# A change to a kernel

A Trainium2 kernel in raw Bass. Each change is traced through the code before it is run; then its result is given, and at the end why.

## The kernel

This version passes the check below. Parts that the changes do not touch are left out, as marked.

~~~python
from contextlib import ExitStack
import concourse.bass as bass
from concourse import mybir
F32 = mybir.dt.float32
I32 = mybir.dt.int32
U32 = mybir.dt.uint32
BF16 = mybir.dt.bfloat16
ALU = mybir.AluOpType
ACT = mybir.ActivationFunctionType
AX = mybir.AxisListType
ds = bass.ds
P = 128
EPS = 1e-5
DT_MID, DT_HALF = (0.1 + 0.001) / 2.0, (0.1 - 0.001) / 2.0
SHARP = 0.5
A_HALF = 5.0
DA_HALF = 8.0
NORM_MAX = 20.0
NORM2_SURE = 399.9
SEG = 10
# ... lines 21 to 25 left out
def model_kernel(nc, x, W_dt_t, b_dt, W_bc_t, A_log, D_param, gate_t, fc1_t, fc1_b, mult_t, fc2_t,
                 fc2_b, s_fc1_t, s_fc1_b, s_mult, s_fc2_t, s_fc2_b, out):
    NB, T, D = x.shape
    N = A_log.shape[1]
    E, F = mult_t.shape[1], mult_t.shape[0]
    FS = s_mult.shape[0]
    TOK = NB * T
    TILES = TOK // P
    KD = D // P
# ... lines 35 to 39 left out
    NORMS = -(-T // SEG)
    Q = 32
# ... lines 42 to 47 left out
    x_skip = nc.dram_tensor("x_skip", (TOK, D), F32, kind="Internal").ap()
    x_mid = nc.dram_tensor("x_mid", (TOK, D), F32, kind="Internal").ap()
# ... lines 50 to 52 left out
    with ExitStack() as ctx:
        def sb(name, shape, dt=F32):
            return ctx.enter_context(nc.sbuf_tensor(name, shape, dt))
# ... lines 56 to 61 left out
        def settle(eng):
            eng.sem_inc(passed, 1)
        def wait(eng, signal, count):
            if not isinstance(count, int) or count > 0:
                eng.wait_ge(signal, count)
# ... lines 67 to 94 left out
        bank = ctx.enter_context(nc.psum_tensor("bank", [P, 8, 512], F32))
# ... lines 96 to 102 left out
        ident = sb("ident", [P, P])
        ones = sb("ones", [P, P])
# ... lines 105 to 108 left out
        KS = FS // P
        GN = GT * P
        G1 = 10
        def shared_expert(phase_sb, weights, g0, n, to, summed_up=None):
            sh = Memory()
            def sb(name, shape):
                return phase_sb(f"{name}_from{g0}", shape)
# ... lines 116 to 129 left out
            def load_xm(sp, j, s):
                if not isinstance(j, int) or j > 1:
                    sp.wait_ge(stored[s], (j - s) * 8)
                sp.dma_start(xm[s][:], group_rows(x_mid, j + g0)).then_inc(xm_loaded[s], 16)
            def store(sp, j, s):
                if summed_up is None:
                    sp.wait_ge(acc_made, 2 * (j + 1))
                else:
                    summed_up(sp, j)
                sp.dma_start(group_rows(to, j + g0), xm[s][:]).then_inc(stored[s], 16)
# ... lines 140 to 150 left out
            def products(pe, weights_ready):
                def turn(j, s):
                    pe.wait_ge(xa_loaded[s], (j - s) * 8 + 16)
                    wait(pe, xaT_made, j)
                    for k in range(KD):
                        for i in range(GT):
                            last = pe.transpose(bank[:, 4 + k, i * P:(i + 1) * P], xa[s][:, i, k * P:(k + 1) * P],
                                                ident[:])
                    last.then_inc(xa_turned, 1)
# ... lines 160 to 185 left out
                def body(j, s):
                    if not isinstance(j, int) or j + 1 < n:
                        turn(j + 1, 1 - s)
                    fc1(j, s)
                    if not isinstance(j, int) or j > 0:
                        fc2(j - 1, 1 - s)
                pairwise(pe, n, body)
                fc2(n - 1, (n - 1) % 2)
            def copy_xT(act, j, s):
                act.wait_ge(xa_turned, j + 1)
                wait(act, x_done, KS * (j - 1))
                act.activation(xaT[s][:], bank[:, 4:6, :], ACT.Copy).then_inc(xaT_made, 1)
            def gelus(act, j, s):
                for i in range(KS):
# ... lines 200 to 203 left out
                    act.activation(sgel[i % 2][:], bank[:, 2 * (i % 2), :], ACT.Gelu,
                                   bias=sb1[:, KS + i:KS + i + 1]).then_inc(gelu_made, 1)
            def glu_part(dve, j, s, i):
# ... lines 207 to 211 left out
                dve.scalar_tensor_tensor(sglu[s][:, i, :], bank[:, 2 * (i % 2) + 1, :], sb1[:, i:i + 1],
                                         sgel[i % 2][:], ALU.add, ALU.mult).then_inc(glu_made, 1)
# ... lines 214 to 230 left out
        with ExitStack() as part:
            def sb(name, shape, dt=F32):
                return part.enter_context(nc.sbuf_tensor(name, shape, dt))
            a_neg = sb("a_neg", [P, KD, N])
            pick = sb("pick", [3 * Q, N, P], BF16)
            pick_c = sb("pick_c", [3 * Q, N], BF16)
            bc3 = sb("bc3", [3 * Q, TOK], BF16)
            c_tok = sb("c_tok", [P, TILES, N])
            iota_i = sb("iota_i", [P, E], I32)
            in_bounds = sb("in_bounds", [P, NORMS])
            tanh_bias = sb("tanh_bias", [P, 1])
            weights_part = ExitStack()
            def sb(name, shape, dt=F32):
                return weights_part.enter_context(nc.sbuf_tensor(name, shape, dt))
# ... lines 245 to 251 left out
            def sb(name, shape, dt=F32):
                return load_part.enter_context(nc.sbuf_tensor(name, shape, dt))
            CH = GT * P
# ... lines 255 to 276 left out
            with nc.Block() as block:
                @block.sync
                def _(sp):
# ... lines 280 to 288 left out
                    sp.dma_start(a_neg[:], A_log.rearrange("(k p) n -> p k n", p=P)).then_inc(c_loaded, 16)
                    def load(g, c):
                        sp.dma_start(xin[c][:], group_rows(x_rows, g)).then_inc(x_loaded[c], 16)
                    for c in range(4):
                        load(c, c)
                    def step(it, c, g):
                        sp.wait_ge(skip_made, g + 1)
                        sp.dma_start(group_rows(x_skip, g), xin[c][:]).then_inc(skip_stored[c], 16)
# ... lines 297 to 301 left out
                def _(pool):
                    pool.memset(wbc[:], 0.0).then_inc(c_made, 1)
                    pool.memset(ident[:], 0.0).then_inc(c_made, 1)
                    pool.memset(pick_f[:], 0.0).then_inc(c_made, 1)
                    pool.memset(ones[:], 1.0).then_inc(c_made, 1)
                    pool.memset(minus_half[:], -0.5).then_inc(c_made, 1)
                    pool.memset(half[:], 0.5).then_inc(c_made, 1)
                    pool.memset(tanh_bias[:], -DT_MID * SHARP / (DT_HALF + 1e-8)).then_inc(c_made, 1)
# ... lines 310 to 321 left out
                    pool.tensor_copy(pick_c[:], pick_f[:, N:2 * N]).then_inc(c_made, 1)
                    def rstds(g, s):
# ... lines 324 to 326 left out
                        pool.tensor_scalar(rstd[s][:], meanvar[s][:, :, 1], EPS, None, ALU.add).then_inc(eps_added, 1)
# ... lines 328 to 330 left out
                    def add_skip(g, c):
                        pool.wait_ge(dx_made, g + 1)
                        pool.tensor_tensor(xin[c][:], xin[c][:], dx[c % 2][:], ALU.add).then_inc(skip_made, 1)
                    def add_log(j, s):
# ... lines 335 to 338 left out
                        pool.tensor_tensor(dt_j, dt_j, mag[s][:], ALU.add).then_inc(sp_made, 1)
# ... lines 340 to 351 left out
                def _(dve):
# ... lines 353 to 391 left out
                    def parts(j, s):
                        dve.wait_ge(mid_made, j + 1)
                        dve.wait_ge(rest_made, j + 1)
                        here = ds(j * CH, CH)
                        dve.tensor_copy(bc3[0:Q, here], top[s][0:Q, :]).then_inc(parts_made, 1)
                        dve.tensor_copy(bc3[Q:2 * Q, here], mid[s][Q:2 * Q, :]).then_inc(parts_made, 1)
# ... lines 398 to 428 left out
                def _(pe):
                    pe.wait_ge(c_made, 16)
                    pe.wait_ge(c_loaded, 160)
                    def turn(g, s):
                        pe.wait_ge(xn_made, g + 1)
                        wait(pe, xT_written, g)
                        for k in range(KD):
                            for i in range(GT):
                                last = pe.transpose(bank[:, 5 + k, i * P:(i + 1) * P], xn[s][:, i, k * P:(k + 1) * P],
                                                    ident[:])
                        last.then_inc(xn_turned, 1)
                    def project(j, s):
                        here = ds(j * CH, CH)
                        pe.wait_ge(xT_written, j + 1)
                        wait(pe, mag_made, j - 1)
                        for e in range(KD):
                            for k in range(KD):
                                pe.matmul(bank[:, 2 * s + e, :], wdt[:, k, e * P:(e + 1) * P],
                                          xT[:, k, here], start=(k == 0), stop=(k == KD - 1))
                        wait(pe, rest_made, j)
                        for k in range(KD):
                            last = pe.matmul(bank[0:3 * Q, 4, :], wbc[:, k, :], xT[:, k, here],
                                             start=(k == 0), stop=(k == KD - 1))
                        last.then_inc(projected, 1)
                    def turn_c(j):
                        pe.wait_ge(parts_made, 3 * (j + 1))
                        pe.wait_ge(c_kept, j + 1)
                        for i in range(GT):
                            last = pe.matmul(bank[:, 7, i * N:(i + 1) * N], bc3[:, ds(j * CH + i * P, P)],
                                             pick_c[:], start=True, stop=True)
                        last.then_inc(c_turned, 1)
                    def step(it, c, g):
                        s = c % 2
                        turn(g, s)
# ... lines 463 to 471 left out
                def _(act):
                    act.wait_ge(c_loaded, 160)
                    act.activation(a_neg[:], a_neg[:], ACT.Tanh, scale=SHARP / (A_HALF + 1e-8)).then_inc(c_a, 1)
                    act.wait_ge(c_a, 1)
                    act.activation(a_neg[:], a_neg[:], ACT.Exp, scale=A_HALF / SHARP).then_inc(c_a, 1)
                    act.wait_ge(c_a, 2)
                    act.mul(a_neg[:], a_neg[:], -SHARP / (DA_HALF + 1e-8)).then_inc(c_a, 1)
                    act.wait_ge(c_a, 3)
                    act.preload_act_table_set("natural_log_exp_and_others")
                    def copy_xT(g):
                        act.wait_ge(xn_turned, g + 1)
                        act.activation(xT[:, :, ds(g * CH, CH)], bank[:, 5:7, :], ACT.Copy).then_inc(xT_written, 1)
                    def logs(j, s):
                        act.wait_ge(projected, j + 1)
                        wait(act, parts_made, 3 * (j - 1))
                        act.activation(top[s][:], bank[0:3 * Q, 4, :], ACT.Copy).then_inc(top_made, 1)
                        act.wait_ge(pos_made, j + 1)
                        wait(act, sp_made, j - 1)
                        settle(act)
                        for e in range(KD):
                            last = act.activation(mag[s][:, e, :], bank[:, 2 * s + e, :], ACT.Abs, bias=bdt[:, e:e + 1])
                        last.then_inc(mag_made, 1)
                        act.wait_ge(mag_made, j + 1)
                        act.activation(mag[s][:], mag[s][:], ACT.Exp, scale=-1.0).then_inc(e_made, 1)
                        act.wait_ge(e_made, j + 1)
                        act.activation(mag[s][:], mag[s][:], ACT.Ln, bias=one_col[:, 0:1]).then_inc(l_made, 1)
                        act.wait_ge(rest_made, j + 1)
                        act.activation(mid[s][:], rest[s][:], ACT.Copy).then_inc(mid_made, 1)
                    def step(it, c, g):
                        copy_xT(g)
                        if not isinstance(g, int) or g > 1:
                            logs(g - 2, c % 2)
                    steps(act, GROUPS, step, 4)
                    logs(GROUPS - 2, 0)
                    logs(GROUPS - 1, 1)
            load_part.close()
            end_phase()
            weights_part.close()
            gT = arena_x[:, :].rearrange("p (k b t) -> p k b t", k=KD, b=NB)
            dtT4 = arena_dt[:, :].rearrange("p (k b t) -> p k b t", k=KD, b=NB)
            bc3v = bc3[:, :].rearrange("r (b t) -> r b t", b=NB)
            fast_part = ExitStack()
            def sb(name, shape, dt=F32):
                return fast_part.enter_context(nc.sbuf_tensor(name, shape, dt))
# ... lines 516 to 527 stand in the diff
                sem("scanned"), sem("turned"), sem("y_added"), sem("sq_made"), sem("sq_summed"))
            norms_checked, bounds_clear, checked = sem("norms_checked"), sem("bounds_clear"), sem("checked")
# ... lines 530 to 709 stand in the diff
                    dve.wait_ge(checked, 2)
# ... lines 711 to 735 stand in the diff
            with nc.If(rescaled > 0):
                nc.all_engine_barrier()
                scan_part = ExitStack()
                def sb(name, shape, dt=F32):
                    return scan_part.enter_context(nc.sbuf_tensor(name, shape, dt))
                W = R * NB
                dA = [sb(f"dA{s}", [P, W * SEG]) for s in range(2)]
                u = sb("u", [P, W * SEG])
                h = sb("h", [P, W * SEG])
                hc = sb("hc", [P, W * SEG])
                t1 = sb("t1", [P, W])
                h0 = sb("h0", [P, W])
                sq = sb("sq", [P, W])
                h_last = sb("h_last", [P, W])
                norm2 = sb("norm2", [P, NB])
                norm = sb("norm", [P, NB])
                scale = sb("scale", [P, NB])
                z_made, tanh_z, dA_made, scanned = sems("z_made"), sems("tanh_z"), sems("dA_made"), sems("scanned")
                b_spread, c_spread, u_made, hc_made = sem("b_spread"), sem("c_spread"), sem("u_made"), sem("hc_made")
                decayed, h0_made, sq_made, sq_summed = sem("decayed"), sem("h0_made"), sem("sq_made"), sem("sq_summed")
                norm2_made, norm_made, eps_in, inv_made = sem("norm2_made"), sem("norm_made"), sem("eps_in"), sem("inv_made")
                scale_made, h0_in, dA_cut, y_made, last_kept = (sem("scale_made"), sem("h0_in"), sem("dA_cut"),
                                                                 sem("y_made"), sem("last_kept"))
                first_state, pick_made = sem("first_state"), sem("pick_made")
                pick_c_all = sb("pick_c_all", [3 * Q, N, P], BF16)
                def rows(buf, L):
                    return buf[:, 0:W * L].rearrange("p (k n b t) -> p k n b t", k=KD, n=N, b=NB)
                def flat_rows(buf, L):
                    return buf[:, 0:W * L].rearrange("p (r b t) -> p r b t", r=R, b=NB)
                HN = N // 2
                def spread(half_no, first_bank, L):
                    return bank[:, first_bank + half_no, 0:HN * NB * L].rearrange("p (n b t) -> p n b t", n=HN, b=NB)
                with nc.Block() as block:
                    def segments(eng, body):
                        def pair(it):
                            for s in range(2):
                                body(it, s, it * 2 + s, SEG)
                        rounds(eng, NSEG // 2, pair)
                        body(NSEG // 2, 0, NSEG, TAIL)
                    @block.gpsimd
                    def _(pool):
                        def body(it, s, seg, L):
                            wait(pool, scanned[s], it)
                            z = rows(dA[s], L)
                            for k in range(KD):
                                last = pool.tensor_tensor(
                                    z[:, k], dtT4[:, k, :, ds(seg * SEG, L)].unsqueeze(1).to_broadcast([P, N, NB, L]),
                                    a_neg[:, k, :].unsqueeze(2).unsqueeze(3).to_broadcast([P, N, NB, L]), ALU.mult)
                            last.then_inc(z_made[s], 1)
                            pool.wait_ge(norm2_made, seg + 1)
                            pool.tensor_tensor(norm[:], norm2[:], half[:, 0:NB], ALU.pow).then_inc(norm_made, 1)
                        segments(pool, body)
                    @block.scalar
                    def _(act):
                        act.preload_act_table_set("exp_and_others")
                        def body(it, s, seg, L):
                            z = dA[s][:, 0:W * L]
                            act.wait_ge(z_made[s], it + 1)
                            act.activation(z, z, ACT.Tanh).then_inc(tanh_z[s], 1)
                            act.wait_ge(tanh_z[s], it + 1)
                            act.activation(z, z, ACT.Exp, scale=DA_HALF / SHARP).then_inc(dA_made[s], 1)
                        segments(act, body)
                    @block.tensor
                    def _(pe):
                        def body(it, s, seg, L):
                            for half_no in range(2):
                                if half_no == 0:
                                    wait(pe, u_made, seg)
                                    settle(pe)
                                for n in range(HN):
                                    last = pe.matmul(spread(half_no, 0, L)[:, n], pick[:, half_no * HN + n, :],
                                                     bc3v[:, :, ds(seg * SEG, L)], start=True, stop=True)
                            last.then_inc(b_spread, 1)
                            for half_no in range(2):
                                if half_no == 0:
                                    wait(pe, hc_made, seg)
                                    settle(pe)
                                for n in range(HN):
                                    last = pe.matmul(spread(half_no, 2, L)[:, n], pick_c_all[:, half_no * HN + n, :],
                                                     bc3v[:, :, ds(seg * SEG, L)], start=True, stop=True)
                            last.then_inc(c_spread, 1)
                            pe.wait_ge(sq_made, seg + 1)
                            wait(pe, norm2_made, seg)
                            pe.matmul(bank[:, 4, 0:W], ones[:], sq[:], start=True, stop=True).then_inc(sq_summed, 1)
# ... lines 820 to 822 left out
                    def _(dve):
                        dve.tensor_copy(pick_c_all[:], pick_c[:].unsqueeze(2).to_broadcast([3 * Q, N, P]))\
# ... lines 825 to 827 left out
                        def body(it, s, seg, L):
                            at = ds(seg * SEG, L)
                            uu, cc = rows(u, L), rows(hc, L)
                            dve.wait_ge(b_spread, seg + 1)
                            for k in range(KD):
                                for half_no in range(2):
                                    n0 = half_no * HN
                                    last = dve.tensor_tensor(
                                        uu[:, k, n0:n0 + HN], gT[:, k, :, at].unsqueeze(1).to_broadcast([P, HN, NB, L]),
                                        spread(half_no, 0, L), ALU.mult)
                            last.then_inc(u_made, 1)
# ... lines 839 to 845 left out
                            dve.tensor_tensor(grid(t1), grid(h_last), d3[:, :, :, 0], ALU.mult).then_inc(decayed, 1)
                            dve.wait_ge(decayed, seg + 1)
                            dve.wait_ge(u_made, seg + 1)
                            dve.tensor_tensor(grid(h0), grid(t1), u3[:, :, :, 0], ALU.add).then_inc(h0_made, 1)
                            dve.memset(d3[:, :, :, 0], 0.0).then_inc(dA_cut, 1)
                            dve.wait_ge(h0_made, seg + 1)
                            dve.tensor_tensor(sq[:], h0[:], h0[:], ALU.mult).then_inc(sq_made, 1)
                            dve.wait_ge(sq_summed, seg + 1)
                            dve.tensor_reduce(norm2[:], bank[:, 4, 0:W].rearrange("p (r b) -> p b r", r=R), AX.X,
                                              ALU.add).then_inc(norm2_made, 1)
                            dve.wait_ge(norm_made, seg + 1)
                            dve.tensor_scalar(norm[:], norm[:], 1e-8, None, ALU.add).then_inc(eps_in, 1)
                            dve.wait_ge(eps_in, seg + 1)
                            dve.reciprocal(scale[:], norm[:]).then_inc(inv_made, 1)
                            dve.wait_ge(inv_made, seg + 1)
                            dve.tensor_scalar(scale[:], scale[:], NORM_MAX, 1.0, ALU.mult, ALU.min).then_inc(scale_made, 1)
                            dve.wait_ge(scale_made, seg + 1)
                            dve.tensor_tensor(u3[:, :, :, 0], grid(h0), scale[:].unsqueeze(1).to_broadcast([P, R, NB]),
                                              ALU.mult).then_inc(h0_in, 1)
                            dve.wait_ge(h0_in, seg + 1)
                            dve.wait_ge(dA_cut, seg + 1)
                            dve.tensor_tensor_scan(h[:, 0:W * L], dA[s][:, 0:W * L], u[:, 0:W * L], 0.0, ALU.mult,
                                                   ALU.add).then_inc(scanned[s], 1)
                            dve.wait_ge(scanned[s], it + 1)
# ... lines 870 to 888 left out
                def sb(name, shape, dt=F32):
                    return turn_part.enter_context(nc.sbuf_tensor(name, shape, dt))
# ... lines 891 to 895 left out
                with nc.Block() as block:
                    @block.sync
                    def _(sp):
                        def body(i):
                            wait(sp, x2_made, i)
                            sp.dma_start(xs[:], x_skip[ds(i * P, P), :]).then_inc(xs_loaded, 16)
                            sp.wait_ge(x2_made, i + 1)
                            sp.dma_start(x_mid[ds(i * P, P), :], x2[:]).then_inc(x2_stored, 16)
# ... lines 904 to 906 left out
                    def _(act):
                        def body(i):
                            wait(act, y_turned, i)
                            act.activation(ycp[:], xT[:, :, ds(i * P, P)], ACT.Copy).then_inc(y_copied, 1)
# ... lines 911 to 913 left out
                        def body(i):
                            pe.wait_ge(y_copied, i + 1)
                            wait(pe, x2_made, i)
                            for k in range(KD):
                                last = pe.transpose(bank[:, 0, k * P:(k + 1) * P], ycp[:, k, :], ident[:])
                            last.then_inc(y_turned, 1)
                        rounds(pe, TILES, body)
                    @block.vector
                    def _(dve):
                        def body(i):
                            dve.wait_ge(xs_loaded, 16 * (i + 1))
                            dve.wait_ge(y_turned, i + 1)
                            wait(dve, x2_stored, 16 * i)
                            dve.tensor_tensor(x2[:], xs[:], bank[:, 0, 0:D], ALU.add).then_inc(x2_made, 1)
# ... lines 928 to 930 left out
        with ExitStack() as part:
            def sb(name, shape, dt=F32):
                return part.enter_context(nc.sbuf_tensor(name, shape, dt))
# ... lines 934 to 942 left out
            def sb(name, shape, dt=F32):
                return route_part.enter_context(nc.sbuf_tensor(name, shape, dt))
# ... lines 945 to 968 left out
            with nc.Block() as block:
                @block.sync
                def _(sp):
                    sp.dma_start(gate[:], gate_t.rearrange("(k p) e -> p k e", p=P)).then_inc(gate_loaded, 16)
                    def store(g, s):
                        sp.wait_ge(xn2_made, g + 1)
                        sp.dma_start(group_rows(x_norm, g), xn2[s][:]).then_inc(xn2_stored[s], 16)
                    def body(it, c, g):
                        wait(sp, xn2_made, g - 3)
                        sp.dma_start(x2[c][:], group_rows(x_mid, g)).then_inc(x2_loaded[c], 16)
                        if not isinstance(g, int) or g > 1:
                            store(g - 2, c % 2)
# ... lines 981 to 985 left out
                def _(pool):
                    def keep(g, s):
                        pool.wait_ge(at_made, g + 1)
                        settle(pool)
                        here = ds(g * GT, GT)
                        pool.tensor_copy(all_logits[:, here, :], logit[s][:, :, 0:E])
                        pool.tensor_copy(all_best[:, here, :], best[s][:, :, 0:TOPK])
                        pool.tensor_copy(best_f[:, here, :], best_at[s][:, :, 0:TOPK]).then_inc(kept, 1)
                    def pair(it):
# ... lines 995 to 1013 left out
                def _(pe):
# ... lines 1015 to 1024 left out
                    def pair(it):
# ... lines 1026 to 1040 left out
                def _(act):
                    act.preload_act_table_set("exp_and_others")
                    def pair(it):
                        for s in range(2):
                            g = it * 2 + s
                            act.wait_ge(xn2_turned, g + 1)
                            wait(act, logit_done, g - 1)
                            act.activation(xn2T[s][:], bank[:, 2 * s:2 * s + 2, :].rearrange("p b (i t) -> p (b i) t", t=D),
                                           ACT.Copy).then_inc(xn2T_made, 1)
                    rounds(act, GROUPS // 2, pair)
                    act.wait_ge(shift_made, 2)
                    act.activation(shifted[:], shifted[:], ACT.Exp).then_inc(exp_made, 1)
                    act.activation(ek[:], ek[:], ACT.Exp).then_inc(exp_made, 1)
# ... lines 1054 to 1140 left out
            def sb(name, shape, dt=F32):
                return rank_part.enter_context(nc.sbuf_tensor(name, shape, dt))
# ... lines 1143 to 1158 left out
            before = sb("before", [P, P])
# ... lines 1160 to 1234 left out
            def sb(name, shape, dt=F32):
                return part.enter_context(nc.sbuf_tensor(name, shape, dt))
# ... lines 1237 to 1240 left out
            def sb(name, shape, dt=F32):
                return shared_part.enter_context(nc.sbuf_tensor(name, shape, dt))
# ... lines 1243 to 1258 left out
            with nc.Block() as block:
# ... lines 1260 to 1268 left out
                    def body(j, s):
                        sh.move(sp, j, s)
# ... lines 1271 to 1318 left out
                    def body(j, s):
                        if not isinstance(j, int) or j + 1 < G1:
                            sh.copy_xT(act, j + 1, 1 - s)
                        if not isinstance(j, int) or j < LOADS:
                            load_part(j)
                        sh.gelus(act, j, s)
# ... lines 1325 to 1327 left out
                def _(dve):
# ... lines 1329 to 1342 left out
                    def body(j, s):
                        sh.glus(dve, j, s)
                        if not isinstance(j, int) or j > 0:
                            sh.add_out(dve, j - 1, 1 - s)
                    pairwise(dve, G1, body)
                    dve.wait_ge(w_loaded, (4 * LOADS + 1) * 16)
                    for k in range(KD):
                        rows_k = w2[:, k, :].rearrange("p (e d) -> p e d", e=E)
                        dve.tensor_tensor(rows_k, rows_k, wmul[:, k, :].unsqueeze(2).to_broadcast([P, E, D]),
                                          ALU.mult).then_inc(w_scaled, 1)
# ... lines 1353 to 1356 left out
            def sb(name, shape, dt=F32):
                return exp_part.enter_context(nc.sbuf_tensor(name, shape, dt))
# ... lines 1359 to 1378 left out
            with nc.Block() as block:
# ... lines 1380 to 1384 left out
                def _(pool):
                    pool.wait_ge(ids_made, 3)
                    def gather(it, c, j):
                        wait(pool, xg_loaded[c], 16 * it)
                        pool.tensor_copy(rt[c][:], tokens[:, c % 2, ds(it * TR + c // 2, 1)]).then_inc(rt_made, 1)
# ... lines 1390 to 1395 left out
                    def scatter(it, c, j):
                        wait(pool, ye_stored[c], 16 * it)
                        pool.tensor_copy(to_slot[c][:], ids[:, c % 2, ds(it * TR + c // 2, 1)]).then_inc(slot_made, 1)
# ... lines 1399 to 1497 left out
                def _(dve):
# ... lines 1499 to 1504 left out
                    def add_bias(c, j):
# ... lines 1506 to 1509 left out
                        dve.tensor_tensor(hid[s][:], bank[:, 2 + s, :], b1[:, ds(e_no * (2 * F), 2 * F)],
                                          ALU.add).then_inc(hid_made, 1)
                    def gate_glu(c, j):
# ... lines 1513 to 1516 left out
                        dve.tensor_tensor(glu[s][:], hid[s][:, 0:F], act_g[s][:], ALU.mult).then_inc(glu_made, 1)
# ... lines 1518 to 1536 left out
            def sb(name, shape, dt=F32):
                return part.enter_context(nc.sbuf_tensor(name, shape, dt))
# ... lines 1539 to 1553 left out
            def summed_up(eng, j):
                eng.wait_ge(summed[TOPK - 1], GT * (place(G1 + j) + 1))
            sh = shared_expert(sb, shared_weights, G1, G2, out_rows, summed_up)
            with nc.Block() as block:
                @block.sync
                def _(sp):
                    def load(q):
                        g, c = order[q], q % RING
                        wait(sp, summed[TOPK - 1], GT * (q - RING + 1))
                        for i in range(GT):
                            t = g * GT + i
                            choices = choice_out[t * P * SLOTS:(t + 1) * P * SLOTS, :]
                            sp.dma_start(y3[c][:, i, :],
                                         choices.rearrange("(p k) d -> p (k d)", k=SLOTS)[:, 0:TOPK * D])\
                              .then_inc(y3_loaded[c], 16)
                        if g < G1:
                            wait(sp, stored[g % RING], 16 * (g // RING))
                            sp.dma_start(total[g % RING], group_rows(x_mid, g)).then_inc(total_loaded[g % RING], 16)
                    def store(g):
                        sp.wait_ge(summed[TOPK - 1], GT * (place(g) + 1))
                        sp.dma_start(group_rows(out_rows, g), total[g % RING]).then_inc(stored[g % RING], 16)
# ... lines 1575 to 1600 left out
                    def body(j, s):
                        if not isinstance(j, int) or j + 2 < G2:
                            sh.load_xa(act, j + 2, s)
                        if not isinstance(j, int) or j + 1 < G2:
                            sh.copy_xT(act, j + 1, 1 - s)
                        sh.gelus(act, j, s)
# ... lines 1607 to 1685 left out
~~~

## The check

Each version is built for the chip and then run in the instruction-level simulator with its race detector on. The run must end, and the outputs must be finite and agree with the reference within bounds. A version can fail by a data race, a semaphore race, a deadlock, NaN or inf, wrong values, a read of memory that it has not written, or a refusal by the build. The simulator fills memory that was never written with NaN and refuses most reads of bytes that still belong to an earlier tile. The race detector takes semaphore waits and drains, with what follows from them, as order. Queue order serves between TensorE's matmuls and transposes, except in the row-tile case below; on another engine it does not order a compute instruction's write after an earlier compute instruction's read, whatever the distance. It also counts as data races, when nothing orders them, two engines on one PSUM bank and 32-partition quadrant, reads included; two matmuls from different row tiles of one tiling mode into one bank and quadrant; and two Pool instructions in which different Q7 cores both read or both write the same 16 partitions, the cores being counted from each operand's start partition. A wait on an engine's compute instruction covers its earlier compute instructions. Most reads of SBUF or PSUM bytes last written under another tensor's name are refused, padding included.

## Change 1, to the kernel above

~~~diff
--- before.py
+++ after.py
@@ -516,12 +516,16 @@
             TB = T // P
             PAIRS = TB // 2
             TH = T // 2
-            decay = [sb(f"decay{s}", [P, KD, T]) for s in range(2)]
-            state = [sb(f"state{s}", [P, KD, T]) for s in range(2)]
+            tanh_z = sb("tanh_z", [P, KD, T])
+            STATES = 3
+            state = [sb(f"state{s}", [P, KD, T]) for s in range(STATES)]
             b_all = [[sb(f"b_all{s}_{hf}", [P, TH]) for hf in range(2)] for s in range(2)]
             sq = [sb(f"state_sq{s}", [P, KD, NORMS]) for s in range(2)]
             y_acc = [sb(f"y_acc{s}", [P, TB, D]) for s in range(2)]
             all_in = sb("all_in", [P, 1])
+            def decay(k):
+                return bank[:, 2 * k:2 * k + 2, :].rearrange("p b t -> p (b t)")
+            TURN, SPREAD, SQ = 4, 6, 7
             tanh_made, decay_made, b_spread, b_copied, u_made = (
                 sem("z_tanh"), sem("decay_made"), sem("b_spread"), sem("b_copied"), sem("u_made"))
             scanned, turned, y_added, sq_made, sq_summed = (
@@ -530,180 +534,149 @@
             acc_loaded, acc_stored = sems("acc_loaded"), sems("acc_stored")
             dt_tanh, dt_made, g_made = sem("dt_tanh"), sem("dt_made"), sem("g_made")
             UNITS = NB * N
-            def batch_of(buf, b):
-                return buf[:, :, ds(b, 1), :].rearrange("p k o t -> p k (o t)")
             with nc.Block() as block:
-                def units(eng, body):
-                    def pair(it):
-                        for bs in range(2):
-                            for n in range(N):
-                                body(it * 2 + bs, bs, n, it * (2 * N) + bs * N + n)
-                    pair(0)
-                    with eng.Fori(1, NB // 2 - 1) as it:
-                        pair(it)
-                    pair(NB // 2 - 1)
-                def more(b):
-                    return not isinstance(b, int) or b + 1 < NB
                 @block.scalar
                 def _(act):
                     act.preload_act_table_set("exp_and_others")
                     def clamp_dt(b):
-                        act.activation(batch_of(dtT4, b), batch_of(dtT4, b), ACT.Tanh, bias=tanh_bias[:, 0:1],
+                        act.activation(dtT4[:, :, b, :], dtT4[:, :, b, :], ACT.Tanh, bias=tanh_bias[:, 0:1],
                                        scale=SHARP / (DT_HALF + 1e-8)).then_inc(dt_tanh, 1)
+                    def square(j):
+                        act.wait_ge(scanned, 2 * (j + 1))
+                        wait(act, sq_summed, j - 1)
+                        act.activation(sq[j % 2][:], state[j % STATES][:, :, 0:T:SEG], ACT.Square).then_inc(sq_made, 1)
                     clamp_dt(0)
-                    def square(n, j):
-                        s = n % 2
-                        act.wait_ge(scanned, j + 1)
-                        wait(act, sq_summed, j - 1)
-                        act.activation(sq[s][:], state[s][:, :, 0:T:SEG], ACT.Square).then_inc(sq_made, 1)
-                    def body(b, bs, n, j):
-                        s = n % 2
+                    for j in range(UNITS):
+                        b, n = j // N, j % N
                         for hf in range(2):
                             act.wait_ge(b_spread, 2 * j + hf + 1)
                             wait(act, u_made, 2 * (j - 2) + hf + 1)
-                            act.activation(b_all[s][hf][:], bank[:, hf, :], ACT.Copy).then_inc(b_copied, 1)
+                            act.activation(b_all[j % 2][hf][:], bank[:, SPREAD, :], ACT.Copy).then_inc(b_copied, 1)
                         if n == 0:
                             act.wait_ge(dt_made, b + 1)
-                        wait(act, scanned, j - 1)
-                        settle(act)
+                        wait(act, decay_made, 2 * j)
                         for k in range(KD):
-                            last = act.activation(decay[s][:, k, :],
-                                                  dtT4[:, k, ds(b, 1), :].rearrange("p o t -> p (o t)"),
-                                                  ACT.Tanh, scale=a_neg[:, k, n:n + 1])
+                            last = act.activation(tanh_z[:, k, :], dtT4[:, k, b, :], ACT.Tanh, scale=a_neg[:, k, n:n + 1])
                         last.then_inc(tanh_made, 1)
                         act.wait_ge(tanh_made, j + 1)
-                        act.activation(decay[s][:], decay[s][:], ACT.Exp, scale=DA_HALF / SHARP)\
-                           .then_inc(decay_made, 1)
-                        if not isinstance(j, int) or j > 0:
-                            square(n + N - 1, j - 1)
-                        if n == 1 and more(b):
+                        for k in range(KD):
+                            wait(act, scanned, 2 * (j - 1) + k + 1)
+                            act.activation(decay(k), tanh_z[:, k, :], ACT.Exp, scale=DA_HALF / SHARP)\
+                               .then_inc(decay_made, 1)
+                        if j > 0:
+                            square(j - 1)
+                        if n == 1 and b + 1 < NB:
                             clamp_dt(b + 1)
-                    units(act, body)
-                    square(N - 1, UNITS - 1)
+                    square(UNITS - 1)
                 @block.gpsimd
                 def _(pool):
                     def times_dt(b, k):
                         pool.wait_ge(dt_made, b + 1)
-                        settle(pool)
-                        g_k = gT[:, k, ds(b, 1), :].rearrange("p o t -> p (o t)")
-                        pool.tensor_tensor(g_k, g_k, dtT4[:, k, ds(b, 1), :].rearrange("p o t -> p (o t)"), ALU.mult)\
-                            .then_inc(g_made, 1)
+                        pool.tensor_tensor(gT[:, k, b, :], gT[:, k, b, :], dtT4[:, k, b, :], ALU.mult).then_inc(g_made, 1)
                     for k in range(KD):
                         times_dt(0, k)
-                    def body(b, bs, n, j):
-                        s = n % 2
+                    for j in range(UNITS):
+                        b, n = j // N, j % N
                         for hf in range(2):
+                            here = slice(hf * TH, (hf + 1) * TH)
                             pool.wait_ge(b_copied, 2 * j + hf + 1)
-                            wait(pool, turned, PAIRS * (j - 2) + (hf + 1) * (PAIRS // 2))
-                            wait(pool, sq_made, j - 1)
+                            wait(pool, turned, PAIRS * (j - STATES) + (hf + 1) * (PAIRS // 2))
+                            wait(pool, sq_made, j - STATES + 1)
                             if n == 0 and hf == 0:
                                 pool.wait_ge(g_made, KD * (b + 1))
-                            settle(pool)
                             pool.tensor_tensor(
-                                state[s][:, :, hf * TH:(hf + 1) * TH],
-                                gT[:, :, ds(b, 1), hf * TH:(hf + 1) * TH].rearrange("p k o t -> p k (o t)"),
-                                b_all[s][hf][:].unsqueeze(1).to_broadcast([P, KD, TH]), ALU.mult).then_inc(u_made, 1)
-                        if n in (4, 6) and more(b):
+                                state[j % STATES][:, :, here], gT[:, :, b, here],
+                                b_all[j % 2][hf][:].unsqueeze(1).to_broadcast([P, KD, TH]), ALU.mult).then_inc(u_made, 1)
+                        if n in (4, 6) and b + 1 < NB:
                             times_dt(b + 1, (n - 4) // 2)
-                    units(pool, body)
                 @block.tensor
                 def _(pe):
-                    def spread(b, n, j):
-                        for hf in range(2):
-                            wait(pe, b_copied, 2 * (j - 1) + hf + 1)
-                            pe.matmul(bank[:, hf, :], pick[:, n, :],
-                                      bc3v[:, ds(b, 1), hf * TH:(hf + 1) * TH].rearrange("r o t -> r (o t)"),
-                                      start=True, stop=True).then_inc(b_spread, 1)
-                    def turn(n, j):
-                        s = n % 2
-                        pe.wait_ge(scanned, j + 1)
-                        for p in range(PAIRS):
-                            wait(pe, y_added, PAIRS * (j - 1) + p + 1)
-                            settle(pe)
-                            for i in range(2):
-                                for k in range(KD):
-                                    t0 = (2 * p + i) * P
-                                    last = pe.transpose(bank[:, 2 + p, i * D + k * P:i * D + (k + 1) * P],
-                                                        state[s][:, k, t0:t0 + P], ident[:])
-                            last.then_inc(turned, 1)
-                    def add_squares(b, bs, n, j):
+                    def spread(j, hf):
+                        b, n = j // N, j % N
+                        wait(pe, b_copied, 2 * j + hf)
+                        pe.matmul(bank[:, SPREAD, :], pick[:, n, :], bc3v[:, b, hf * TH:(hf + 1) * TH],
+                                  start=True, stop=True).then_inc(b_spread, 1)
+                    def turn(j, p):
+                        pe.wait_ge(scanned, 2 * (j + 1))
+                        wait(pe, y_added, PAIRS * j + p - 1)
+                        for i in range(2):
+                            for k in range(KD):
+                                t0 = (2 * p + i) * P
+                                last = pe.transpose(bank[:, TURN + p % 2, i * D + k * P:i * D + (k + 1) * P],
+                                                    state[j % STATES][:, k, t0:t0 + P], ident[:])
+                        last.then_inc(turned, 1)
+                    def add_squares(j):
+                        b, n = j // N, j % N
                         pe.wait_ge(sq_made, j + 1)
                         if n == 0:
-                            wait(pe, norms_checked, b - 1)
-                            settle(pe)
+                            wait(pe, norms_checked, b)
                         for k in range(KD):
-                            last = pe.matmul(bank[:, 6 + bs, 0:NORMS], ones[:], sq[n % 2][:, k, :],
+                            last = pe.matmul(bank[:, SQ, (b % 2) * P:(b % 2) * P + NORMS], ones[:], sq[j % 2][:, k, :],
                                              start=(n == 0 and k == 0), stop=(n == N - 1 and k == KD - 1))
                         last.then_inc(sq_summed, 1)
-                    spread(0, 0, 0)
-                    spread(0, 1, 1)
-                    def body(b, bs, n, j):
-                        if not isinstance(j, int) or j + 2 < UNITS:
-                            spread(b + (n + 2) // N, (n + 2) % N, j + 2)
-                        turn(n, j)
-                        if not isinstance(j, int) or j > 0:
-                            if n == 0:
-                                add_squares(b - 1, 1 - bs, N - 1, j - 1)
-                            else:
-                                add_squares(b, bs, n - 1, j - 1)
-                    for j in range(2 * N):
-                        body(j // N, j // N, j % N, j)
-                    with pe.Fori(1, NB // 2 - 1) as it:
-                        for i in range(2 * N):
-                            body(it * 2 + i // N, i // N, i % N, it * (2 * N) + i)
-                    for j in range(UNITS - 2 * N, UNITS):
-                        body(j // N, j // N % 2, j % N, j)
-                    add_squares(NB - 1, 1, N - 1, UNITS - 1)
+                    for j in range(2):
+                        for hf in range(2):
+                            spread(j, hf)
+                    for j in range(UNITS):
+                        if j + 2 < UNITS:
+                            spread(j + 2, 0)
+                        turn(j, 0)
+                        turn(j, 1)
+                        if j + 2 < UNITS:
+                            spread(j + 2, 1)
+                        if j > 0:
+                            add_squares(j - 1)
+                        turn(j, 2)
+                        turn(j, 3)
+                    add_squares(UNITS - 1)
                 @block.vector
                 def _(dve):
                     dve.memset(in_bounds[:], 1.0).then_inc(bounds_clear, 1)
                     dve.wait_ge(bounds_clear, 1)
-                    def check(b, bs):
+                    def check(b):
                         dve.wait_ge(sq_summed, (b + 1) * N)
-                        settle(dve)
-                        dve.scalar_tensor_tensor(in_bounds[:], bank[:, 6 + bs, 0:NORMS], NORM2_SURE, in_bounds[:],
-                                                 ALU.is_le, ALU.min).then_inc(norms_checked, 1)
+                        dve.scalar_tensor_tensor(in_bounds[:], bank[:, SQ, (b % 2) * P:(b % 2) * P + NORMS], NORM2_SURE,
+                                                 in_bounds[:], ALU.is_le, ALU.min).then_inc(norms_checked, 1)
                         dve.wait_ge(norms_checked, b + 1)
                     def make_dt(b):
                         dve.wait_ge(dt_tanh, b + 1)
-                        settle(dve)
-                        dve.tensor_scalar(batch_of(dtT4, b), batch_of(dtT4, b), DT_HALF / SHARP, DT_MID, ALU.mult,
+                        dve.tensor_scalar(dtT4[:, :, b, :], dtT4[:, :, b, :], DT_HALF / SHARP, DT_MID, ALU.mult,
                                           ALU.add).then_inc(dt_made, 1)
+                    def scan(j, k):
+                        dve.wait_ge(decay_made, 2 * j + k + 1)
+                        dve.wait_ge(u_made, 2 * (j + 1))
+                        h = state[j % STATES][:, k, :]
+                        dve.tensor_tensor_scan(h, decay(k), h, 0.0, ALU.mult, ALU.add).then_inc(scanned, 1)
+                    def add_y(j, p):
+                        b, n = j // N, j % N
+                        if n == 0 and p == 0:
+                            dve.wait_ge(acc_loaded[b % 2], 16 * (b // 2 + 1))
+                        dve.wait_ge(turned, PAIRS * j + p + 1)
+                        wait(dve, y_added, PAIRS * (j - 1) + p + 1)
+                        for i in range(2):
+                            t = 2 * p + i
+                            last = dve.scalar_tensor_tensor(
+                                y_acc[b % 2][:, t, :], bank[:, TURN + p % 2, i * D:(i + 1) * D],
+                                c_tok[:, b * TB + t, n:n + 1], y_acc[b % 2][:, t, :], ALU.mult, ALU.add)
+                        last.then_inc(y_added, 1)
                     make_dt(0)
-                    def add_y(b, bs, n, j):
-                        s = n % 2
-                        if n == 0:
-                            dve.wait_ge(acc_loaded[bs], (b - bs) * 8 + 16)
-                        for p in range(PAIRS):
-                            dve.wait_ge(turned, PAIRS * j + p + 1)
-                            wait(dve, y_added, PAIRS * (j - 1) + p + 1)
-                            for i in range(2):
-                                block_no = 2 * p + i
-                                last = dve.scalar_tensor_tensor(
-                                    y_acc[bs][:, block_no, :], bank[:, 2 + p, i * D:(i + 1) * D],
-                                    c_tok[:, ds(b * TB + block_no, 1), n:n + 1].rearrange("p o n -> p (o n)"),
-                                    y_acc[bs][:, block_no, :], ALU.mult, ALU.add)
-                            last.then_inc(y_added, 1)
-                    def body(b, bs, n, j):
-                        s = n % 2
-                        dve.wait_ge(decay_made, j + 1)
-                        dve.wait_ge(u_made, 2 * j + 2)
-                        for k in range(KD):
-                            last = dve.tensor_tensor_scan(state[s][:, k, :], decay[s][:, k, :], state[s][:, k, :],
-                                                          0.0, ALU.mult, ALU.add)
-                        last.then_inc(scanned, 1)
-                        if n == 2 and (not isinstance(j, int) or b > 0):
-                            check(b - 1, 1 - bs)
-                        if not isinstance(j, int) or j > 0:
-                            if n == 0:
-                                add_y(b - 1, 1 - bs, N - 1, j - 1)
-                            else:
-                                add_y(b, bs, n - 1, j - 1)
-                        if n == 2 and more(b):
+                    for j in range(UNITS):
+                        b, n = j // N, j % N
+                        scan(j, 0)
+                        if n == 1 and b > 0:
+                            check(b - 1)
+                        if j > 0:
+                            add_y(j - 1, 0)
+                            add_y(j - 1, 1)
+                        scan(j, 1)
+                        if j > 0:
+                            add_y(j - 1, 2)
+                            add_y(j - 1, 3)
+                        if n == 2 and b + 1 < NB:
                             make_dt(b + 1)
-                    units(dve, body)
-                    add_y(NB - 1, 1, N - 1, UNITS - 1)
-                    check(NB - 1, 1)
+                    for p in range(PAIRS):
+                        add_y(UNITS - 1, p)
+                    check(NB - 1)
                     dve.tensor_reduce(all_in[:], in_bounds[:], AX.X, ALU.min).then_inc(checked, 1)
                     dve.wait_ge(checked, 1)
                     dve.tensor_scalar(out_of_bounds[:], all_in[:], 0.5, None, ALU.is_lt).then_inc(checked, 1)
@@ -711,25 +684,21 @@
                 @block.sync
                 def _(sp):
                     def rows_of(t, b):
-                        return t[ds(b * T, T), :].rearrange("(i p) d -> p i d", p=P)
-                    def load(b, bs, earlier):
-                        if earlier:
-                            sp.wait_ge(acc_stored[bs], (b - bs) * 8)
-                        sp.dma_start(y_acc[bs][:], rows_of(x_skip, b)).then_inc(acc_loaded[bs], 16)
-                    def store(b, bs):
+                        return t[b * T:(b + 1) * T, :].rearrange("(i p) d -> p i d", p=P)
+                    def load(b):
+                        wait(sp, acc_stored[b % 2], 16 * (b // 2))
+                        sp.dma_start(y_acc[b % 2][:], rows_of(x_skip, b)).then_inc(acc_loaded[b % 2], 16)
+                    def store(b):
                         sp.wait_ge(y_added, (b + 1) * (N * PAIRS))
-                        sp.dma_start(rows_of(x_mid, b), y_acc[bs][:]).then_inc(acc_stored[bs], 16)
-                    load(0, 0, False)
-                    load(1, 1, False)
-                    store(0, 0)
-                    with sp.Fori(1, NB // 2) as it:
-                        load(it * 2, 0, True)
-                        store(it * 2 - 1, 1)
-                        load(it * 2 + 1, 1, True)
-                        store(it * 2, 0)
-                    store(NB - 1, 1)
-                    for bs in range(2):
-                        sp.wait_ge(acc_stored[bs], 16 * (NB // 2))
+                        sp.dma_start(rows_of(x_mid, b), y_acc[b % 2][:]).then_inc(acc_stored[b % 2], 16)
+                    load(0)
+                    load(1)
+                    for b in range(NB):
+                        store(b)
+                        if b + 2 < NB:
+                            load(b + 2)
+                    for s in range(2):
+                        sp.wait_ge(acc_stored[s], 16 * (NB // 2))
             fast_part.close()
             end_phase()
             rescaled = nc.values_load(out_of_bounds[0:1, 0:1], min_val=0, max_val=1)
~~~

### Trace

1. Hunks, in the diff's order.
 - Tensors: `decay` (two SBUF buffers) goes. `tanh_z` and a third `state` come in. `decay(k)` is now PSUM banks 2k and 2k+1. `TURN, SPREAD, SQ = 4, 6, 7`.
 - All loops over units become Python loops; `settle` calls, `batch_of` and `more` go.
 - ACT: one spread bank, tanh into `tanh_z`, one Exp per k, `scanned` counted 2 per unit, `decay_made` 2 per unit.
 - Pool: `state[j % STATES]`, waits at distance 3.
 - PE: spread in bank 6, turns in banks 4 and 5, squares in bank 7 at columns `(b % 2) * P`.
 - DVE: scans split by k, `add_y` interleaved, `check` at n == 1.
 - SP: unrolled loads and stores of `y_acc`.

2. Shapes. The old turns used `bank[:, 2 + p]` up to the old squares at 6, so PAIRS = 4, TB = 8, T = 1024, TH = 512, KD = 2, NORMS = 103. `decay(k)` is 2 × 512 fp32 = 1024 = T, so KD = 2 fills banks 0-3. Banks 4, 5, 6 and 7 are disjoint from it. SBUF: two 8 KiB buffers leave, two of 8 KiB come in; there is no growth.

3. Legality. Exp writes fp32 to PSUM from ACT: the PSUM page of the Trainium skill allows ScalarE 4-byte writes. `tensor_tensor_scan(h, decay(k), h, ...)` has one PSUM input and one SBUF input, and that page allows one PSUM tensor input to VectorE. Pool touches only `state`, `gT`, `dtT4` and `b_all`, all SBUF. All start at partition 0. A write over two consecutive banks is a plain contiguous row in `bank`; the one-bank limit is stated for matmul outputs.

4. Decay banks, ACT against DVE. Does Exp of unit j overwrite a bank still being scanned? `wait(act, scanned, 2 * (j - 1) + k + 1)`: unit 0 has no wait, unit 1 waits 1 then 2, unit 63 waits 125 then 126. DVE issues scan(j,0) then scan(j,1), each incrementing once, so count 2(j-1)+k+1 is exactly scan(j-1,k). In the other direction, `decay_made, 2 * j + k + 1` is Exp (j,k). While ACT writes banks 0-1, DVE may read 2-3; different banks do not collide.

5. `tanh_z` is single. The tanh of unit j waits `decay_made >= 2*j`, which is both Exps of j-1; Exp waits `tanh_made, j + 1`, on the last of two tanhs, which covers the first. Write and read are ordered both ways.

6. Bank 6, PE against ACT. Spread number q = 2j+hf waits `b_copied >= q`, so every earlier copy is done. The copy waits `b_spread >= q+1`. At q=0 there is no wait; q=1 waits 1; q=127 waits 127. `b_all[j % 2][hf]` is rewritten after `u_made >= 2(j-2)+hf+1`, the Pool product that read it.

7. Banks 4 and 5. Turn number r = 4j+p uses bank 4 + r%2, since 4j is even. It waits `y_added >= r-1`, meaning add r-2, the previous reader of that bank. r=2 waits 1, r=4 waits 3, r=255 waits 254. DVE reads after `turned >= r+1`. Could the PE be writing one bank while DVE reads it? The next writer of add r's bank is turn r+2, which waits `y_added >= r+1`. Closed.

8. Bank 7. `start` of batch b at unit bN clears bits of the whole bank, both column halves. Is batch b-1's sum still needed? `if n == 0: wait(pe, norms_checked, b)` holds the start until check(b-1) has read. That check waits `sq_summed >= bN`, the last matmuls of b-1, so no PE write is in flight during its read. For b=0 the wait is skipped, with nothing before it. Groups never interleave, so the zero region harms nothing. Columns reach 128+103 = 231.

9. `state` ring of 3. Pool unit j, half hf, overwrites unit j-3. It waits `turned >= 4(j-3)+2(hf+1)`: turns p=0,1 read times 0-511, p=2,3 read 512-1023, matching the half. It waits `sq_made >= j-2`, which is square(j-3). j=3, hf=0: turned 2, sq_made 1. Turns and square follow both scans through `scanned >= 2(j+1)`. `scan` waits `u_made >= 2(j+1)`, both halves, before reading. Closed.

10. `sq[j % 2]`: square(j) waits `sq_summed >= j-1`, which is add_squares(j-2). `add_squares` waits `sq_made >= j+1`. `y_acc` in `add_y` waits its same pair of the earlier unit, `4(j-1)+p+1`; a new batch waits `acc_loaded`, and load(b+2) waits `acc_stored` of b, after `y_added >= 32`-type totals of (b+1)·N·4. SP order load 0, 1, store 0, load 2, store 1 has no cycle.

11. dt chain. clamp_dt(b+1) at n=1 on ACT, make_dt at n=2 on DVE, times_dt at n=4 and 6 on Pool, used at n=0 of b+1 behind `dt_made` and `g_made`. The in-place updates touch only batch b+1 columns while b is being read. Nothing overlaps.

12. Deadlock, first trips. PE prologue: spread(1,1) waits `b_copied` 3, made at ACT trip 1's start. ACT trip 0 needs only dt_made 1, from DVE's prologue. PE trip 0: spread(2,0) waits 4, ACT trip 1's second copy, before any Exp of it. turn(0,0) and turn(0,1) need scans of unit 0. spread(2,1) waits 5, ACT trip 2; that needs ACT trip 1's Exps (`scanned` 1, 2) and square(0), none depending on PE's rest. turn(0,2) waits y_added 1, in DVE trip 1 after scan(1,0), which needs decay_made 3 and u_made 4. DVE then does add_y(0,1), scan(1,1), add_y(0,2); no cycle.

13. Deadlock, middle trip. PE trip j: spread(j+2,1) waits ACT trip j+2's first copy, so ACT trip j+1: square(j) needs `sq_summed >= j-1`, from PE trip j-1, and `scanned >= 2(j+1)`. scan(j,1) sits behind add_y(j-1,0) and (j-1,1), turned in PE trip j-1. turn(j,0) waits y_added 4j-1, add_y(j-1,2) in DVE trip j, turned in PE trip j-1. All go backwards.

14. Batch border. Does check(b-1), now at n=1 between the two scans, block its own producer? It waits `sq_summed >= bN`, made in PE trip bN after turn(bN,1) and spread(bN+2,1). Those need scan(bN,1) and add_y(bN-1,3), both DVE trip bN, and ACT trip bN+1, whose Exps need only scans of unit bN. add_squares(bN) comes in PE trip bN+1, after scan(bN+1,1), thus after check. No cycle.

15. Last trip: j=63 has no spreads; add_squares(62), then add_squares(63) after square(63). Four add_y and check(7) finish. The loss of `settle` removes increments of `passed`; its definition is `eng.sem_inc(passed, 1)`, and no printed line waits on `passed`; lines that might are left out. Each data order above rests on its own semaphore.

16. Names: later `tanh_z = sems(...)` rebinds the Python name after this block has been built, as `scanned` is rebound. Numbers are unchanged: same tanh, Exp scale, scan, C weighting and per-batch sum over N and KD.

17. The riskiest new access is ACT writing `decay(k)` in PSUM while DVE scans; the `scanned, 2 * (j - 1) + k + 1` wait closes it. The tightest cycle candidate, the check at n=1, closes by step 14. No fault was found; a pass is expected.

Verdict before the run: it passes the check (chance of passing: 88 in 100).

### Result

The version passed the check. It also gave the right result on a Trainium2 chip.

## Why change 1 passed

A near version failed with a data race:

~~~text
PsumBankConflict: PSUM bank conflict (core 0): DVE READ(bank) and the earlier PE WRITE(bank) both use PSUM bank 7, partitions 0-31, and nothing orders them: the earlier instruction is PE instruction #482 and engine DVE is only synchronized with PE instructions through #479.
Prior Instruction I-3753 :  PE Matmult out=[dt.float32@bank_set+3712:[[4096, 128], [1, 103]]] in=[dt.float32@state_sq0_set+103:[[206, 128], [1, 103]], dt.float32@ones_set:[[128, 128], [1, 128]]] start_tensor_calc=False stop_tensor_calc=False tile_size=(128, 128) tile_position=(0, 0)  update:S[sq_summed_of1]++1
[cut]
~~~

From that version to this one:

~~~diff
--- before.py
+++ after.py
@@ -610,5 +610,5 @@
                         pe.wait_ge(sq_made, j + 1)
                         if n == 0:
-                            wait(pe, norms_checked, b - 1)
+                            wait(pe, norms_checked, b)
                         for k in range(KD):
                             last = pe.matmul(bank[:, SQ, (b % 2) * P:(b % 2) * P + NORMS], ones[:], sq[j % 2][:, k, :],
@@ -664,10 +664,10 @@
                         b, n = j // N, j % N
                         scan(j, 0)
+                        if n == 1 and b > 0:
+                            check(b - 1)
                         if j > 0:
                             add_y(j - 1, 0)
                             add_y(j - 1, 1)
                         scan(j, 1)
-                        if n == 2 and b > 0:
-                            check(b - 1)
                         if j > 0:
                             add_y(j - 1, 2)
~~~

The change puts both batches' squared norms into one PSUM bank, `SQ` = 7, where the old kernel used `bank[:, 6 + bs, 0:NORMS]`, a bank per parity. Disjoint columns do not help: the check counts two engines on one bank and quadrant as a race, and the PSUM page says such accesses collide on trn2 even on disjoint columns.

The near version kept `norms_checked, b - 1`, enough only with two banks. Its message shows a PE write at 3712 = 7 × 512 + 128, an odd batch's columns. It reads `state_sq0` at 103, so k = 1, and DVE is synchronized only through #479. The PE order `turn(j, 1)`, `spread(j + 2, 1)`, two matmuls fits #479 to #482. The pair is likely the squares of batch b's first unit against `check(b - 1)`, which then stood at n == 2, after `scan(j, 1)`.

Here `wait(pe, norms_checked, b)` holds those matmuls until the check has read. The move to n == 1 orders them too: `turn` waits `scanned, 2 * (j + 1)`, and the second of those scans follows the check on DVE. Either edit alone was not run. In the other direction, `check` waits `sq_summed, (b + 1) * N`, and no later PE write to bank 7 can have begun.

The trace in hindsight. Steps 8 and 14 decided it. Step 8 found the whole-bank hazard and its wait; step 14 found that the check's new place adds a second order and makes no cycle.

Step 12 is false in "ACT trip 0 needs only dt_made 1": it also waits `b_spread` at 1 and 2 and `tanh_made` at 1. The first two are met by the PE prologue, the last by ACT itself, so the finding stands.

The last-trip numbers of steps 4, 6, 7 and 15 (unit 63, spread 127, turn 255, `check(7)`) rest on a guess of 64 units and eight batches; N and NB are not printed. The result settles the PSUM scans of step 3 and the dropped `settle` calls of step 15 for this version.

To carry over. When a change folds two alternating PSUM banks into one, recount the waits that allowed a distance of two: where they share a quadrant, the next group's matmuls and the read of the group just before it must now be ordered, here by the first matmul's wait for that read, even where the columns differ.
